# A change to a kernel

A Trainium2 kernel in Tile. Each change is traced through the code before it is run; then its result is given, and at the end why.

## The inputs

The reference program's inputs, by name, type and shape:

~~~text
x: float32 [4, 8, 512, 512]
L0_conv_Wq: float32 [512, 512]
L0_conv_bnq_g: float32 [512]
L0_conv_bnq_b: float32 [512]
L0_conv_bnq_m: float32 [512]
L0_conv_bnq_v: float32 [512]
L0_conv_Wk: float32 [512, 512]
L0_conv_bnk_g: float32 [512]
L0_conv_bnk_b: float32 [512]
L0_conv_bnk_m: float32 [512]
L0_conv_bnk_v: float32 [512]
L0_conv_Wv: float32 [512, 512]
L0_conv_bnv_g: float32 [512]
L0_conv_bnv_b: float32 [512]
L0_conv_bnv_m: float32 [512]
L0_conv_bnv_v: float32 [512]
L0_conv_Wp: float32 [512, 512]
L0_conv_bnp_g: float32 [512]
L0_conv_bnp_b: float32 [512]
L0_conv_bnp_m: float32 [512]
L0_conv_bnp_v: float32 [512]
L0_conv_bias_table: float32 [1023, 8]
L0_conv_gate_scale: float32 [512]
L0_conv_gate_shift: float32 [512]
L1_conv_w: float32 [8, 1, 13, 13]
L2_conv_weight: float32 [8, 8, 3, 3]
L2_conv_bias: float32 [8]
L3_conv_weight: float32 [8, 8, 3, 3]
L3_conv_bias: float32 [8]
~~~

## The kernel

This version passes the check below. Parts that the changes do not touch are left out, as marked.

~~~python
import math
from contextlib import ExitStack
import numpy as np
import concourse.bass as bass
import concourse.tile as tile
from concourse import bass_isa, mybir
from concourse._compat import with_exitstack
from concourse.masks import make_identity
F32 = mybir.dt.float32
BF16 = mybir.dt.bfloat16
F16 = mybir.dt.float16
F32R = mybir.dt.float32r
F8 = mybir.dt.float8e4
AF = mybir.ActivationFunctionType
ALU = mybir.AluOpType
AX = mybir.AxisListType
PSUM = bass.MemoryType.PSUM
P = 128
T, B, N, D, H = 4, 8, 512, 512, 8
DH = D // H
NC = N // P
SQ = 32
G = 4
PAIR = B // G
EPS = 1e-5
MAX_Q = 127.0
ROUND = 12582912.0
K1, R1 = 13, 6
PH, NV = 4, D // 4
# ... lines 30 to 32 left out
SHIFTS = 4
# ... lines 34 to 36 left out
OCT, QUAD = 8, 4
HALF, QP = P // 2, P // 4
W2_N = N // W2_ROWS
N_PREP = W2_N // 2 + 1
N_3 = W2_N // 2 + 1
LAG = 2
HN = N // 2
SPIKE = 2.0**-6
HEADS_HELD = 4
RING = W2_N + 2 * LAG + 5
BN = [f"L0_conv_bn{n}_{s}" for n in "qkvp" for s in "gbmv"]
COLS = BN + ["L0_conv_gate_scale", "L0_conv_gate_shift"]
# ... lines 49 to 63 left out
    def rows(n, first_out, slots):
        into = np.zeros((3, B, 2, n, n, B), np.float32)
        for o in range(n):
            for k in range(2):
                for i, row in enumerate(slots):
                    dy = row + k * n - (o + first_out) + 1
                    if 0 <= dy < 3:
                        into[dy, np.arange(B), k, o, i, np.arange(B)] = 1
        return into.reshape(3 * B, -1)
# ... lines 73 to 75 left out
def network(ctx: ExitStack, tc: tile.TileContext, i: dict, out: bass.AP):
# ... lines 77 to 80 left out
    const = ctx.enter_context(tc.tile_pool(name="const", bufs=1))
    small = ctx.enter_context(tc.tile_pool(name="small", bufs=2))
    block = const.tile([P, P], F32, name="block")
    nc.gpsimd.dma_start(block, i["c128"][:, :P])
    ident = const.tile([P, P], F32, name="ident")
    make_identity(nc, ident)
    n_half = PAIR * N * 2
    avg = const.tile([P, P], F32, name="avg")
    nc.vector.memset(avg, 1.0 / n_half)
    neg_half = const.tile([P, 4 * G], F32, name="neg_half")
# ... lines 91 to 93 left out
    ):
        mean, m2 = stats[:, :, :, 1], stats[:, :, :, 2]
        gs = [P, n_groups]
        buf = small.tile([P, n_groups, n], F32, tag="gbuf", name=f"gbuf_{name}", bufs=1)
        part_sum = small.tile(gs, F32, tag="gsum", name=f"gsum_{name}")
        m = small.tile(gs, F32, tag=f"gmean_{bufs}", name=f"gmean_{name}", bufs=bufs)
        r = small.tile(gs, F32, tag=f"grstd_{bufs}", name=f"grstd_{name}", bufs=bufs)
        masks = mask.unsqueeze(1).to_broadcast([P, n_groups, n]) if mask is not None else None
        def over_partitions(src):
            nc.vector.tensor_reduce(part_sum, src, AX.X, ALU.add)
            if share is not None:
                nc.vector.tensor_scalar_mul(part_sum, part_sum, share)
            yield
            ps = psum.tile(gs, F32, tag="misc", name=f"gps_{name}")
            nc.tensor.matmul(ps, lhsT=weights, rhs=part_sum, start=True, stop=True)
            yield
            return ps
# ... lines 111 to 127 left out
    def group_stats(*args, **kwargs):
        steps = group_steps(*args, **kwargs)
        while True:
            try:
                next(steps)
            except StopIteration as end:
                return end.value
    r1 = const.tile([P, G, T], F32, name="r1")
    mr1 = const.tile([P, G, T], F32, name="mr1")
    band1d = tc.dram_tile([K1_P, W1_OUT * B * SHIFTS * PH], F32, name="band1d")
    w_sum = const.tile([P, B], F32, name="w_sum")
    def norm1(g, psum):
        m, r = group_stats(
            st1[g].rearrange("p t b c k (h z) -> p t (b c k h) z", z=3), T, PAIR * NC * 4, None,
            avg, psum, f"x1_{g}", n_each=D // 4, share=0.5,
        )
        nc.vector.tensor_copy(r1[:, g, :], r)
        nc.vector.tensor_mul(mr1[:, g, :], m, r)
    first = ctx.enter_context(ExitStack())
    shared = first.enter_context(tc.tile_pool(name="shared", bufs=1))
    st1 = [shared.tile([P, T, PAIR, NC, 2, 6], F32, name=f"st1_{g}") for g in range(2)] * 2
# ... lines 149 to 152 left out
    def pool(name, bufs=1, **where):
        return tc.tile_pool(name=name, bufs=bufs, reuse_waits="tile", **where)
    late = ctx.enter_context(pool("late", side="right"))
    c_late = late.tile([P, P + G + 1], F32, name="c_late")
# ... lines 157 to 159 left out
    m2 = late.tile([P, T, G], F32, name="m2")
    r2 = late.tile([P, T, G], F32, name="r2")
    most = late.tile([P, G], F32, name="most")
# ... lines 163 to 167 left out
    with ExitStack() as s:
        ps_1 = s.enter_context(pool("ps_2", space=PSUM))
        st2 = s.enter_context(pool("st2")).tile(
# ... lines 171 to 192 left out
):
    nc = tc.nc
    half_scale = 0.5 / math.sqrt(D)
    def pool(name, bufs=1, **where):
        return s.enter_context(tc.tile_pool(name=name, bufs=bufs, **where))
    ps_mm = pool("ps_mm", 7, space=PSUM)
    ps_1 = pool("ps_1", space=PSUM)
    w_raw = shared.tile([P, 3, NC, D], F32, tag="raw", name="w_raw")
    w_sums = shared.tile([P, 3, 3, 2, HN], F32, tag="sums", name="w_sums")
    eye = shared.tile([K1_P, SHIFTS, M1], F32, name="eye")
    at_w = {"k": 0, "v": 1, "q": 2}
    tables = pool("tables", HEADS_HELD)
    spiking = pool("spiking")
    xqp = pool("xq0")
    x_raw = pool("x_raw", 3)
    wpool = pool("w0")
    c_kv = wpool.tile([P, 2, 2, HN], F32, name="c2_kv")
    c_q = wpool.tile([P, NC], F32, name="c2_q")
    values = wpool.tile([P, 3], F32, name="values")
    nc.vector.memset(values, 1.0)
    nc.vector.memset(values[:, :1], SPIKE)
    c_p = wpool.tile([P, D], F32, name="c2_p")
    wpT = [wpool.tile([P, NC, D], F32R, name=f"wp_{j}") for j in range(2)]
    cols = wpool.tile([P, len(COLS), NC], F32, name="cols")
    a_half = wpool.tile([P, 4, NC], F32, name="a_half")
    c_half = wpool.tile([P, 4, NC], F32, name="c_half")
    xp = pool("x0", 4)
    small0 = pool("s0", 4)
    x1p = pool("x1p", 3)
    state = pool("state")
    work = pool("work")
    def load_weights(n, engine):
        rows = i[f"wT_{n}"].rearrange("(q c a) e -> q a c e", c=NC, a=SQ)
        for q in range(P // SQ):
            engine.dma_start(w_raw[q * SQ : (q + 1) * SQ, at_w[n]], rows[q])
    nc.scalar.dma_start(cols.rearrange("p a b -> p (a b)"), i["cols"])
    bn = cols[:, :16, :].rearrange("p (n s) c -> p n s c", s=4)
    def batch_norms():
        neg_half = wpool.tile([P, 4, NC], F32, name="nh0")
# ... lines 232 to 245 left out
    def as_rows_of(cols, rows):
        n = cols.shape[1]
        ps = ps_1.tile([n, P], F32, tag="misc", name="ps_rows")
        nc.tensor.transpose(ps, cols, ident)
        nc.scalar.copy(rows[:n], ps)
        return rows[:n]
    def along_free(rows, j):
        n = rows.shape[0]
        ps = ps_mm.tile([P, D], F32, tag="mm", name="ps_free")
        for c in range(NC):
            at = NC * j + c
            nc.tensor.matmul(
                ps[:, c * P : (c + 1) * P], lhsT=ident[:n, at : at + 1].to_broadcast([n, P]),
                rhs=rows, start=c == 0, stop=True, skip_group_check=True,
            )
        return ps
    def phases(x):
        return x.rearrange("p (v g) -> p g v", g=PH)
    def scale_weights(n):
        j = "qkvp".index(n)
        scale = along_free(a_rows, j)
        for k in range(NC):
            w = w_raw[:, at_w[n], k, :]
            nc.vector.tensor_mul(w, w, scale)
    def shift_kv():
        for n in "kv":
            ps = along_free(c_rows, "qkv".index(n))
            nc.scalar.mul(c_kv[:, :, at_w[n], :], ps.rearrange("p (o e) -> p o e", o=2), 2.0)
    def w_quarter(i, o):
        return w_raw[:, :, 2 * i : 2 * i + 2, o * HN : (o + 1) * HN]
    w_of = {
        1: w_quarter(0, 0), 2: w_quarter(1, 0), 3: w_quarter(1, 1), 4: w_quarter(0, 1),
        5: w_sums[:, :, 0], 6: w_sums[:, :, 1], 7: w_sums[:, :, 2],
    }
    def sum_weights(first, end):
        cut = slice(first, end)
        b11, b21, b22, b12, t1, t2, t3 = (w_of[n][:, cut] for n in range(1, 8))
        nc.vector.tensor_sub(t3, b22, b12)
        nc.vector.tensor_sub(t1, b12, b11)
        nc.vector.tensor_sub(t2, b22, t1)
        nc.vector.tensor_sub(b12, b21, t2)
    n_h, n_u = N - 1, HN + P
    def split_bias():
        parts = tc.dram_tile([H, 3 * 3 * n_h], BF16, name="bias_parts")
        src = state.tile([3 * H, 2, n_h], F32, tag="h_o", name="bias_table")
        own, same = src[:, 0, :], src[:, 1, :]
        nc.vector.memset(same, 0.0)
        def rows(first):
            return bass.AP(i["table"].tensor, first * N // 2, [[2 * N - 1, H], [1, n_h]])
# ... lines 295 to 301 left out
        part = state.tile([3 * H, 3, n_h], BF16, tag="h_p", name="bias_part")
# ... lines 303 to 306 left out
        for x in range(3):
            nc.scalar.dma_start(
                bass.AP(
                    parts.tensor, parts.offset + x * 3 * n_h, [[9 * n_h, H], [n_h, 3], [1, n_h]]
                ),
                part[x * H : (x + 1) * H],
            )
        return parts
    held = {"x": [], "own": []}
    order = {n: [h for _ in range(B * T // 2) for h in range(H)] for n in held}
    def fetch(kind, n=1):
        first, n_x = (0, 1) if kind == "x" else (1, 2)
        for h in order[kind][:n]:
            table = tables.tile([P, n_x, 3, n_u], BF16, tag=f"t_{kind}", name=f"table_{kind}")
            nc.sync.dma_start(
                table.rearrange("p x z u -> p (x z) u"),
                bass.AP(
                    parts.tensor, parts.offset + (3 * h + first) * 3 * n_h,
                    [[1, P], [n_h, 3 * n_x], [1, n_u]],
                ),
            )
            held[kind].append(table)
        del order[kind][:n]
    def load_out(pool, tag, first, n):
        rows = []
        for k in range(first, first + n):
            rows.append(pool.tile([P, D], F32, tag=tag, name=f"wp32_{k}"))
            nc.scalar.dma_start(rows[-1], i["wT_p"][k * P : (k + 1) * P, :])
        return rows
    def prepare_out():
        wp_rows = load_out(x1p, "x1", 0, 2) + load_out(work, "so", 2, 1)
        gate_scale, gate_shift = cols[:, 16, :], cols[:, 17, :]
        scale_wp = work.tile([P, 2, D], F32, tag="so8", name="scale_wp")
        scale, wp = scale_wp[:, 0, :], scale_wp[:, 1, :]
        nc.scalar.copy(scale, along_free(a_rows, 3))
        shift = ps_1.tile([P, NC], F32, tag="misc", name="shift")
        for k in range(NC):
# ... lines 344 to 359 left out
            )
            nc.scalar.copy(wpT[0][:, k, :], wp)
            nc.vector.tensor_sub(wp, wp, wpT[0][:, k, :].bitcast(F32))
            nc.scalar.copy(wpT[1][:, k, :], wp)
        yield
        c = c_half[:, 3, :]
        nc.vector.tensor_sub(c, shift, bn[:, 3, 2, :])
        nc.vector.tensor_mul(c, c, a_half[:, 3, :])
        nc.vector.scalar_tensor_tensor(c, bn[:, 3, 1, :], 0.5, c, op0=ALU.mult, op1=ALU.add)
        yield
        own = as_rows_of(c, rows[:, 1])
        yield
        nc.scalar.mul(c_p.rearrange("p (g v) -> p g v", g=PH), phases(along_free(own, 0)), 2.0)
    def load_x(b, t, name):
        got = []
        for c in range(NC):
            xt = xp.tile([P, D], F32, tag="x", name=f"{name}_{b}_{t}_{c}")
            nc.sync.dma_start(xt, x_in[t, b, c * P : (c + 1) * P, :])
            got.append(xt)
        return got
    def load_last(b, t):
        tiles = [x_raw.tile([P, 2, N], F32, tag="x", name=f"xr_{b}_{t}_{c}") for c in range(2)]
        got = [tiles[c // 2][:, c % 2, :] for c in range(NC)]
        for c in range(NC):
            nc.sync.dma_start(got[c], x_in[t, b, c * P : (c + 1) * P, :])
        return got
    def load_quarters(b, t):
        xt = xqp.tile([P, N // SQ, P], F32, tag="xq", name=f"xq_{b}_{t}")
        rows = x_in[t, b].rearrange("(j s) (q f) -> q s j f", s=SQ, f=P)
        for q in range(P // SQ):
            nc.sync.dma_start(xt[q * SQ : (q + 1) * SQ], rows[q])
        return xt
    def as_rows(xt):
        flat = xt.rearrange("p j f -> p (j f)")
        return [flat[:, c * D : (c + 1) * D] for c in range(NC)]
    def count(xt, stats, pair):
        for c in range(NC):
            nc.vector.bn_stats(stats[:, pair, c, :], xt[c])
    def norm_of(g, t, stats):
        return group_stats(
            stats.rearrange("p b c (h z) -> p (b c h) z", z=3).unsqueeze(1), 1, PAIR * NC * 2,
            None, avg, ps_1, f"x0_{g}_{t}", bufs=2 * T + 1,
        )
    def new_stats(g, t):
        return small0.tile([P, PAIR, NC, 6], F32, tag="st0", name=f"st0_{g}_{t}")
    def neuron_o(ps, j, t, spikes):
        scale, most = half_scale * 2**t, float(2**t)
        h = h_of["o"][:, j, :]
        v = work.tile([P, N], F32, tag="v", name="v_o", bufs=2)
        if t == 0:
            nc.scalar.mul(v, ps, scale)
        else:
            nc.vector.scalar_tensor_tensor(v, ps, scale, h, op0=ALU.mult, op1=ALU.add)
        nc.vector.tensor_scalar(spikes, v, most, None, op0=ALU.is_ge, saturate=False)
        if t < T - 1:
            nc.vector.scalar_tensor_tensor(h, v, most, v, op0=ALU.is_lt, op1=ALU.mult)
    def new_spikes():
        return {
            "q": spiking.tile([P, NC, 2, N], F8, tag="q", name="q"),
            "v": spiking.tile([P, NC, H, 2, DH], F8, tag="v", name="v"),
            "both": spiking.tile([P, 2, H, 2, DH], F8, tag="both", name="both"),
            "kvb": [],
        }
    def product(kind, cc, x, n, ps, start=False):
        w, x = w_of[n], x[n]
        for kk in range(2):
            if kind == "kv":
                mm = nc.tensor.matmul(
                    ps, lhsT=x[:, kk, cc * P : (cc + 1) * P], rhs=w[:, :2, kk, :],
                    start=start and kk == 0, stop=kk == 1, skip_group_check=True,
                )
        for c in range(2) if kind == "q" else ():
            for kk in range(2):
                mm = nc.tensor.matmul(
                    ps[:, c, :], lhsT=w[:, 2, kk, c * P : (c + 1) * P], rhs=x[:, kk, :],
                    start=start and c == 0 and kk == 0, stop=kk == 1, skip_group_check=True,
                )
        return mm.ins
    def unit(kind, cc, n, got):
        t = steps[n][1]
        two = t % 2
        x = xns[n]
        def new(name):
            return ps_mm.tile([P, 2, HN], F32, tag="mm", name=f"ps_{kind}_{name}")
        def of(half, o):
            if kind == "kv":
                c = 2 * half + cc
                spikes = (
                    got["k"][:, c, o * HN : (o + 1) * HN], got["v"][:, c, 4 * o : 4 * o + 4, two, :]
                )
                return h_of["kv"][:, c, o], c_kv[:, o], spikes
            c = c_q[:, 2 * o : 2 * o + 2].unsqueeze(2).to_broadcast([P, 2, HN])
            cut = slice(half * HN, (half + 1) * HN)
            return h_of["q"][:, o, half], c, got["q"][:, 2 * o : 2 * o + 2, two, cut]
        def evict(ps, half, o):
            h, c, spikes = of(half, o)
            v = work.tile([P, 2, HN], F32, tag="v", name=f"v_{kind}", bufs=2)
            op = nc.vector.scalar_tensor_tensor(
                v, c if t == 0 and half == 0 else h, 0.5, ps, op0=ALU.mult, op1=ALU.add
            )
            potentials.append(op.ins)
            if kind == "kv":
                for own, out in zip(
                    (v[:, 0, :], v[:, 1, :].rearrange("p (h e) -> p h e", e=DH)), spikes
                ):
                    one = values[:, :1].to_broadcast([P, HN])
                    if out.ndim == 3:
                        one = one.rearrange("p (h e) -> p h e", e=DH)
                    nc.vector.scalar_tensor_tensor(
                        out, own, 1.0, one, op0=ALU.is_ge, op1=ALU.mult, saturate=False
                    )
            else:
                nc.vector.scalar_tensor_tensor(
                    spikes, v, 1.0, values[:, 1:].unsqueeze(2).to_broadcast([P, 2, HN]),
                    op0=ALU.is_ge, op1=ALU.mult, saturate=False,
                )
            if t == T - 1:
                return
            nc.vector.scalar_tensor_tensor(h, v, 1.0, v, op0=ALU.is_lt, op1=ALU.mult)
            if kind == "kv":
                nc.gpsimd.tensor_add(h, h, c)
        def mul(ps, n, start=False):
            return product(kind, cc, x, n, ps, start)
        a = new("a")
        yield mul(a, 1, True)
        g = new("g")
        mul(g, 7, True)
        b = new("b")
        seeds.append(nc.scalar.copy(b, a).ins)
        twice = work.tile([P, 2, HN], F32, tag="twice", name="twice")
        nc.scalar.mul(twice, g, 2.0)
        for o in range(2):
            h, c, _ = of(1, o)
            nc.gpsimd.tensor_add(h, c if t == 0 else h, twice)
        yield
        mul(b, 6)
        yield
        e = new("e")
        seeds.append(nc.scalar.copy(e, b).ins)
        mul(a, 2)
        evict(a, 0, 0)
        yield
        mul(b, 5)
        yield
        f = new("f")
        seeds.append(nc.scalar.copy(f, b).ins)
        mul(e, 4)
        evict(f, 1, 1)
        evict(e, 1, 0)
        yield
        mul(b, 3)
        evict(b, 0, 1)
        yield
    def shift_q(n):
        if 0 <= n <= last and steps[n][1] < T - 1:
            for c in range(NC):
                h = h_of["q"][:, c // 2, :, c % 2, :]
                nc.scalar.activation(h, h, AF.Identity, bias=c_q[:, c : c + 1])
    def add_halves(got, t):
        v, two, i16 = got["v"], t % 2, mybir.dt.int16
        nc.vector.tensor_tensor(
            got["both"][:, :, :, two, :].bitcast(i16), v[:, :2, :, two, :].bitcast(i16),
            v[:, 2:, :, two, :].bitcast(i16), op=ALU.add,
        )
    def keys_values(got, t):
        k, v, two = got["k"], got["v"], t % 2
        kv = ps_mm.tile([P, NC, P], F32, tag="mm", name="ps_kv")
# ... lines 527 to 533 left out
        kvb = spiking.tile([P, NC, P], F16, tag="kvb", name="kvb", bufs=2)
        nc.vector.tensor_mul(kvb, kv, block.unsqueeze(1).to_broadcast([P, NC, P]))
        got["kvb"].append(kvb)
    def attend(got, t):
        q = got["q"]
        v, both = got["v"], got["both"]
        spikes = work.tile([P, NC, 2, N], F8, tag="so8", name="so8")
        common, own, final = {}, {}, {}
        def biased(out, src, h, table, start):
            for c in range(2):
                u = P * c
                for z in range(3):
                    nc.tensor.matmul(
                        out, lhsT=src[:, c, h].rearrange("p t e -> p (t e)"),
                        rhs=table[:, z, u : u + HN],
                        start=start and c == 0 and z == 0, stop=c == 1 and z == 2,
                        skip_group_check=True,
                    )
        def shared_part(j):
            common[j] = ps_mm.tile([P, 2, HN], F32, tag="mm", name="ps_x")
            for two in range(2):
                table = held["x"].pop(0)
                biased(common[j][:, two, :], both, 2 * j + two, table[:, 0], two == 0)
            if 2 * j + HEADS_HELD < H:
                fetch("x", 2)
        def seed(h):
            own[h] = ps = ps_mm.tile([P, 2, HN], F32, tag="mm", name="ps_own")
            nc.scalar.copy(
                ps, common[h // 2][:, h % 2, :].unsqueeze(1).to_broadcast([P, 2, HN])
            )
        def own_part(h):
            ps = own[h]
            table = held["own"].pop(0)
            biased(ps[:, 1, :], v[:, 2:], h, table[:, 0], False)
            biased(ps[:, 0, :], v[:, :2], h, table[:, 1], False)
            if h + HEADS_HELD < H:
                fetch("own")
        def move(h):
            j, two = divmod(h, 2)
            if two == 0:
                final[j] = [ps_mm.tile([P, N], F32, tag="mm", name=f"ps_f{a}") for a in range(2)]
            rows = own.pop(h).rearrange("p a n -> p (a n)")
            for a in range(2):
                nc.scalar.copy(
                    final[j][a][two * DH : (two + 1) * DH, :], rows[a * DH : (a + 1) * DH, :]
                )
        def finish(j):
            ps = final.pop(j)
            for a in range(2):
                nc.tensor.matmul(
                    ps[a], lhsT=got["kvb"][a][:, j, :], rhs=q[:, j, a, ::-1], start=False, stop=True,
                    skip_group_check=True,
                )
                neuron_o(ps[a], j, t + a, spikes[:, j, a, :])
# ... lines 588 to 591 left out
        for j in range(NC):
# ... lines 593 to 601 left out
            finish(j)
        return spikes
    def project_out(so, c, xt, b, t):
        dst = x1d[t][b]
        last = D + 2 * R1 - 1
        ps = ps_mm.tile([P, D], F32, tag="mm", name="ps_out")
        late = b == B - 1 and t >= T - 2
        pool_, tag, n_bufs = (x_raw, "sums", 3) if late else (work, "so", 1)
        tokens = pool_.tile([P, NC, P], F32R, tag=tag, name="so", bufs=n_bufs)
        with tc.issue_after(placed[-1]) if placed and not late else ExitStack():
            nc.scalar.copy(tokens, so[:, :, t % 2, ::-1][:, :, c * P : (c + 1) * P])
        for k in range(NC):
            for z in range(2):
                nc.tensor.matmul(
                    ps, lhsT=tokens[:, k, :], rhs=wpT[z][:, k, :],
                    start=k == 0 and z == 0, stop=k == NC - 1 and z == 1,
                )
        h = h_of["p"][:, c, :]
        v = work.tile([P, D], F32, tag="v", name="v_p", bufs=2)
        if x1_last and c < 3:
            x1 = x1_last[0][:, c]
        else:
            x1 = x1p.tile([P, PH, X1_U], F32, tag="x1", name=f"x1s_{b}_{t}_{c}")
        by_phase = phases(xt)
        halves = []
        for z in range(2):
            f, u = (2 * z + R1) % PH, (2 * z + R1) // PH
            two = slice(2 * z, 2 * z + 2)
            halves.append((two, x1[:, f : f + 2, u : u + NV]))
            with tc.issue_after(seeds[-1]):
                op = nc.scalar.copy(halves[z][1], by_phase[:, two, :])
        placed.append(op.ins)
        nc.vector.scalar_tensor_tensor(
            v, c_p if t == 0 else h, 0.5, ps, op0=ALU.mult, op1=ALU.add
        )
        for z, (two, own) in enumerate(halves):
            nc.vector.scalar_tensor_tensor(
                own, v.rearrange("p (g v) -> p g v", g=PH)[:, two, :], 1.0, own,
                op0=ALU.is_ge, op1=ALU.add,
            )
            nc.vector.bn_stats(st1[b // PAIR][:, t, b % PAIR, c, z, :], own)
        if t < T - 1:
            nc.vector.scalar_tensor_tensor(h, v, 1.0, v, op0=ALU.is_lt, op1=ALU.mult)
            nc.gpsimd.tensor_add(h, h, c_p)
        for f in range(PH):
            right = D + R1 + (f - R1 - D) % PH
            for first, end, mirror in ((f, R1, 2 * R1), (right, last + 1, 2 * (last - R1))):
                n = len(range(first, end, PH))
                u, fm, um = first // PH, (mirror - first) % PH, (mirror - first) // PH
                nc.gpsimd.tensor_copy(
                    x1[:, f, u : u + n], x1[:, fm, um - n + 1 : um + 1][:, ::-1]
                )
        flat = x1.rearrange("p f u -> p (f u)")
        at = R1 + c * P
        nc.gpsimd.dma_start(dst[at : at + P, :], flat)
        for n in range(R1):
            if c == 0:
                nc.sync.dma_start(dst[n : n + 1, :], flat[R1 - n : R1 - n + 1, :])
            if c == NC - 1:
                row = P - 1 - R1 + n
                nc.sync.dma_start(dst[X1_R - 1 - n : X1_R - n, :], flat[row : row + 1, :])
    steps = [(b, t) for b in range(B) for t in range(T)]
    last = len(steps) - 1
    norms, xs, xns, due = {}, {}, {}, []
    potentials, seeds, placed, x1_last = [], [], [], []
    def statistics(g, t, pair, xt, later=False):
        key = g, t
        if pair == 0:
            norms[key] = new_stats(g, t)
        count(xt, norms[key], pair)
        if pair == PAIR - 1:
            if later:
                due.append(key)
            else:
                settle(key)
    def settle(key):
        m, r = norm_of(*key, norms[key])
        shift = small.tile([P, 1], F32, tag="shift", name=f"shift_{key[0]}_{key[1]}")
        nc.vector.scalar_tensor_tensor(shift, m, -1.0, r, op0=ALU.mult, op1=ALU.mult)
        norms[key] = shift, r
    small = pool("norms", 2 * T + 1)
    def normalise(n):
        if n <= last:
            b, t = steps[n]
            shift, r = norms[b // PAIR, t]
            if n == 0:
                flat = xs[n].rearrange("p j f -> p (j f)")
                nc.vector.tensor_scalar(flat, flat, r, shift, op0=ALU.mult, op1=ALU.add)
                return
            for xt in as_rows(xs[n]):
                nc.scalar.activation(xt, xt, AF.Identity, bias=shift, scale=r)
    def transpose(n, i):
        if n <= last:
            got = x_raw.tile([P, 2, N], F32, tag="x", name="x_raw")
            for k in range(2):
                at = (2 * i + k) * SQ
                nc.vector.transpose(
                    got[:, k, :].rearrange("p (j s) -> p j s", s=SQ), xs[n][:, :, at : at + SQ]
                )
            xns.setdefault(n, {}).update(
                {(1, 2)[i]: got[:, :, :HN], (7, 4)[i]: got[:, :, HN:]}
            )
            if i == 1:
                del xs[n]
    def sum_x(n, part):
        if n <= last:
            x, eng = xns[n], nc.gpsimd
            if part == 0:
                x[5], x[6], x[3] = (
                    x_raw.tile([P, 2, HN], F32, tag="sums", name=f"x_sum{k}") for k in (1, 2, 4)
                )
                eng.tensor_add(x[5], x[7], x[4])
                eng.tensor_sub(x[7], x[1], x[7])
            else:
                eng.tensor_sub(x[6], x[5], x[1])
                eng.tensor_sub(x[3], x[2], x[6])
    def load(n):
        if n <= last:
            xs[n] = load_quarters(*steps[n])
    def next_group(n):
        g, j = divmod(n + 1, PAIR * T)
        if g + 1 < G:
            t, pair = divmod(j, PAIR)
            statistics(g + 1, t, pair, load_x((g + 1) * PAIR + pair, t, "xs"), later=True)
    def start_layer1():
        band = shared.tile([K1_P, W1_OUT, B, SHIFTS, PH], F32, tag="sums", name="band1")
        nc.sync.dma_start(band.rearrange("p r c s o -> p (r c s o)"), band1d)
        x = shared.tile([K1_P, W1_N, X1_U], F32, tag="raw", name="x1_0_0")
        load_image(nc, x, x1d[0][0])
        bt = shared.tile([K1_P, SHIFTS, M1], F32, name="bt_0_0")
        image_bands(nc, bt, band, 0, r1[:, 0, 0:1], eye)
        return band, eye, x, bt
    h_of = {
        "kv": state.tile([P, NC, 2, 2, HN], F32, tag="h_kv", name="h_kv"),
        "q": state.tile([P, 2, 2, 2, HN], F32, tag="h_q", name="h_q"),
    }
    some = state.tile([1, D], BF16, tag="h_p", name="some")
    nc.vector.memset(some, 1.0)
    for _ in range(7):
        nc.tensor.matmul(
            ps_mm.tile([P, D], F32, tag="mm", name="ps_set"), lhsT=some[:, :P], rhs=some,
            start=True, stop=True,
        )
    normed = batch_norms()
    rows = work.tile([P, 2, P], F32, name="rows")
    a_rows = as_rows_of(a_half.rearrange("p n c -> p (n c)"), rows[:, 0])
    c_rows = as_rows_of(c_half[:, :3, :].rearrange("p n c -> p (n c)"), rows[:, 1])
    with tc.issue_after(normed):
        load(0)
        statistics(0, 0, 0, as_rows(xs[0]))
        statistics(0, 0, 1, load_x(1, 0, "xs"))
        for n in "vkq":
            load_weights(n, nc.sync)
    normalise(0)
    transpose(0, 0)
# ... lines 757 to 762 left out
    def all_units(n):
        for kind, cc in (("kv", 0), ("kv", 1), ("q", 0)):
            if n <= last:
                yield from unit(kind, cc, n, spikes)
            else:
                for _ in range(7):
                    yield
    outs = (3, 6, 10, 13)
    for n in range(last + 3):
        done = n - 2
        if done >= 0:
            b, t = steps[done]
            residual = load_last(b, t) if done == last else load_x(b, t, "xr")
            if done == last:
                x1_last.append(xqp.tile([P, 3, PH, X1_U], F32, tag="xq", name="x1_last"))
            if done % 2 == 0:
                so = attend(spikes, t)
            if done == last - 1:
                head = start_layer1()
        if n <= last:
            if n % 2 == 0:
                spikes = new_spikes()
            spikes["k"] = spiking.tile([P, NC, D], F8, tag="k", name="k")
            g, j = divmod(n, PAIR * T)
            if n > 0:
                load(n + 1)
# ... lines 789 to 797 left out
        if n == 1:
            preparing = prepare_out()
            banding = bands1(tc, i, band1d, w_sum, eye, ps_1, state)
        for slot, op in enumerate(all_units(n)):
            if done >= 0 and slot in outs:
                c = outs.index(slot)
                project_out(so, c, residual[c], b, t)
            if n == 0 and slot == 0:
                first = op
                shift_kv()
            if n == 0 and slot == 3:
                with tc.issue_after(first), tc.issue_after(potentials[0]):
                    load(1)
                    statistics(0, 1, 0, as_rows(xs[1]))
                    statistics(0, 1, 1, load_x(1, 1, "xs"))
# ... lines 813 to 815 left out
            if n == 0 and slot == 7:
                with tc.issue_after(potentials[1]), tc.issue_after(seeds[0]):
                    parts = split_bias()
                    next_group(-1)
# ... lines 820 to 848 left out
        if n == 1:
            for name in "op":
                h_of[name] = state.tile([P, NC, N], F32, tag=f"h_{name}", name=f"h_{name}")
    return head
def bands1(tc, i, band1d, w_sum, eye, psum, state):
# ... lines 854 to 856 left out
    scratch = state.tile([P, 2 * P + B * n_w + PH * n_p + B], F32, tag="h_p", name="bands1")
    at = 0
    def part(n_part, n):
        nonlocal at
        at += n
        return scratch[:n_part, at - n : at]
# ... lines 863 to 876 left out
    rest = band1d.rearrange("p (r m) -> p r m", r=W1_OUT)
    nc.scalar.dma_start(rest, zeros.unsqueeze(1).to_broadcast([K1_P, W1_OUT, P]))
    yield
    ps = psum.tile([n_p, P], F32, tag="misc", name="ps_band")
# ... lines 881 to 894 left out
    ps = psum.tile([P, B], F32, tag="misc", name="ps_sum")
    nc.tensor.matmul(ps, lhsT=zeros[:K1, :], rhs=rows, start=True, stop=True)
    nc.vector.tensor_copy(w_sum, ps)
def load_image(nc, xt, src):
    row, n_half = PH * X1_U, W1_N // 2
    for w0 in (0, n_half):
        nc.sync.dma_start(
            xt[:, w0 : w0 + n_half, :],
            bass.AP(
                src.tensor, src.offset + w0 * W1_OUT * row,
                [[X1_U, K1_P], [W1_OUT * row, n_half], [1, X1_U]],
            ),
        )
def image_bands(nc, bt, band, b, r, eye):
    for z in range(SHIFTS):
        split = [x.rearrange("p (r o) -> p r o", o=PH) for x in (bt[:, z, :], eye[:, z, :])]
        nc.vector.scalar_tensor_tensor(
            split[0], band[:, :, b, z, :], r[:K1_P], split[1], op0=ALU.mult, op1=ALU.add
        )
class Layer1:
# ... lines 915 to 928 left out
    def image(self, g, b, t, off):
# ... lines 930 to 934 left out
        else:
            xt = self.xp.tile([K1_P, W1_N, X1_U], F32, tag="x", name=f"x1_{b}_{t}")
            load_image(nc, xt, self.x1d[t][b])
            bt = self.bp.tile([K1_P, SHIFTS, M1], F32, tag="bt", name=f"bt_{b}_{t}")
            image_bands(nc, bt, self.band, b, self.r1[:, g, t : t + 1], self.eye)
        xo = self.op.tile([P, n_half // N_PS1, N_PS1 * NV], F32, tag="xo", name=f"xo1_{b}_{t}")
        for a in range(n_half // N_PS1):
            ps = self.ps_c.tile([P, N_PS1 * NV], F32, tag="conv", name="ps_conv1")
# ... lines 943 to 974 left out
    def group(self, g):
        nc = self.nc
        n_a = W1_N // 2 // N_PS1
        self.ends[g] = [
            self.bp.tile([P, T, PAIR, n_a], F32, tag=name, name=f"{name}_{g}") for name in ("hi", "lo")
        ]
        for b in range(g * PAIR, (g + 1) * PAIR):
            off = self.bp.tile([P, T], F32, tag="off", name=f"off_{b}")
# ... lines 983 to 1016 left out
def weights23(tc, i, pool, early, ps_1, ident, inside):
    nc = tc.nc
    def col(name, n=1):
        return pool.tile([P, n], F32, name=name)
# ... lines 1021 to 1023 left out
    into = early["x"].tile([P, 2, D], F32, tag="x", name="into2")
    into2 = into.rearrange("p n d -> p (n d)")[:n_taps, :n2]
    nc.scalar.dma_start(into2, i["c24"][:, :n2])
    parts = early["y"].tile([P, 2, D], F32, tag="y", name="parts")
# ... lines 1028 to 1038 left out
    def banded(into, taps, n, band, name):
        size, n_c = n * B, taps.shape[1]
        for k in range(2):
            ps = ps_1.tile([P, n, n_c], F32, tag="misc", name=f"ps_{name}")
# ... lines 1043 to 1054 left out
    band3 = pool.tile([P, 2, 4, QP], F32, name="band3")
    banded(into3, w3, QUAD, band3, "band3")
    w["band3"] = band3[:, :, :3, :]
    w["sum3"] = pool.tile([P, 2, QP], F32, name="sum3")
# ... lines 1059 to 1061 left out
    wall = early["y"].tile([P, 2, D], F32, tag="y", name="wall")
# ... lines 1063 to 1071 left out
    w["band2"] = band2 = pool.tile([P, 3, 3, HALF], BF16, name="band2")
    banded(into2, w2, OCT, band2, "band2")
    nc.vector.tensor_scalar_mul(band2[:, 2], band2[:, 0], inside)
    w["xq"] = [pool.tile([P, 2, PH + 2, NV], BF16, name=f"xq_{j}") for j in range(3)]
    for xq in w["xq"]:
        nc.gpsimd.memset(xq, 0.0)
    w["st3"] = [pool.tile([P, W2_N, 6], F32, name=f"st3_{j}") for j in range(2)]
    w["sums"] = [pool.tile([P, 2, W2_N], F32, name=f"sums_{j}") for j in range(2)]
# ... lines 1080 to 1085 left out
):
# ... lines 1087 to 1090 left out
    wpool = s.enter_context(pool("w2", 2))
    one = wpool.tile([P, 1], F32, name="most_1")
    nc.vector.tensor_reduce(one, most, AX.X, ALU.max)
    ps = ps_1.tile([1, P], F32, tag="misc", name="ps_most")
    nc.tensor.transpose(ps, one, ident)
    top = wpool.tile([1, 1], F32, name="top")
# ... lines 1097 to 1099 left out
    ones = wpool.tile([1, P], F32, name="ones_1")
    nc.vector.memset(ones, 1.0)
    ps = ps_1.tile([P, 1], F32, tag="misc", name="ps_top")
    nc.tensor.matmul(ps, lhsT=ones, rhs=top, start=True, stop=True)
    sx = wpool.tile([P, 1], F32, name="sx")
# ... lines 1105 to 1107 left out
    for mine, src in ((w["m"], m2), (w["r"], r2)):
        own = wpool.tile([P, T, G], F32, tag="own", name="own")
# ... lines 1110 to 1115 left out
    x3 = s.enter_context(pool("x3")).tile([P, RING, PH + 2, NV], F32, name="x3")
    free, slots, edged = list(range(RING)), {}, set()
    ahead, ready = {}, {}
    def rows_of(t, row, n, n_p):
        src = x2d[t]
        return bass.AP(
            src.tensor, src.offset + row * B * D, [[D, n_p], [W2_ROWS * B * D, n], [1, D]]
        )
    def load(t, p):
        ahead[t, p] = xt = early["x"].tile([P, 2, D], F32, tag="x", name=f"x2_{t}_{p}")
        first = 2 * p * W2_ROWS
        if p in (0, N_PREP - 1):
            nc.gpsimd.memset(xt[QP:HALF, 0, :], 0.0)
        if p == N_PREP - 1:
            nc.sync.dma_start(xt[HALF - B : HALF, :1, :], rows_of(t, first - 1, 1, B))
            return
        for a in range(2):
            end = (a + 1) * HALF
            nc.sync.dma_start(
                xt[a * HALF : end - B, :, :], rows_of(t, first + a * OCT, 2, HALF - B)
            )
            j = 1 if p == 0 and a == 0 else 0
            nc.sync.dma_start(
                xt[end - B : end, j:, :],
                rows_of(t, first + a * OCT - 1 + j * W2_ROWS, 2 - j, B),
            )
    def part_of(p):
        return (slice(QP, HALF), slice(0, 1)) if p == N_PREP - 1 else (slice(0, P), slice(0, 2))
    def tiles_apart(t, p):
        tiles = part_of(p)[1]
        return [slice(j, j + 1) for j in range(2)] if (t, p) == (0, 0) else [tiles]
    def normalise(t, p):
        own = part_of(p)[0]
        x = ahead.pop((t, p))
        y = early["y"].tile([P, 2, D], F32, tag="y", name="y2")
        for j in tiles_apart(t, p):
            op = nc.scalar.activation(
                y[own, j, :], x[own, j, :], AF.Identity, bias=w["mr"][own, t : t + 1],
                scale=w["r"][own, t : t + 1],
            )
        if p < N_PREP - 1:
            for a in range(2):
                end = (a + 1) * HALF
                nc.scalar.dma_start(
                    x[end - B : end, :, :],
                    rows_of(t, 2 * p * W2_ROWS + (a + 1) * OCT - 1, 2, B),
                )
        ready[t, p] = x, y
        return op.ins
    def quantise(t, p):
        x, y = ready[t, p]
        own, n = part_of(p)
# ... lines 1168 to 1179 left out
    def per(t):
        return 4 if t == 0 else 2
    def token(weights, at):
        ps = ps_1.tile([P, 1], F32, tag="misc", name="token")
        own = weights[at:, :]
        nc.tensor.matmul(
            ps[: P - at, :], lhsT=own, rhs=own[:, :1], start=True, stop=True,
            tile_position=(at, 0),
        )
    def products2(ps, t, k, dx, last):
        halves = [slice(a * HALF, (a + 1) * HALF) for a in range(2)]
        for a, half in enumerate(halves):
# ... lines 1192 to 1204 left out
    def layer2(t, p):
        for k in (2 * p, 2 * p + 1) if p < N_PREP - 1 else (W2_N,):
            if k < W2_N:
                open2[k] = ps_2.tile([P, D], F32, tag="conv2", name="ps_conv2")
# ... lines 1209 to 1222 left out
    def evict2(t, k, ps):
        x = ready[t, k // 2][0][:, k % 2, :]
        slots[t, k] = free.pop(0)
        own = x3[:, slots[t, k], :, :]
# ... lines 1227 to 1234 left out
        if summed:
            square = wpool.tile([P, D], BF16, tag="square", name="square")
# ... lines 1237 to 1244 left out
    def norm3(t):
# ... lines 1246 to 1263 left out
        zero = wpool.tile([P, 1], F32, tag="zero", name="zero")
        pad = wpool.tile([P, PH + 2, NV], F32, tag="pad", name="pad")
        band = wpool.tile([P, 2, 3, QP], F32, tag="band", name="band_t")
        const = wpool.tile([P, 1], F32, tag="const", name="const")
        def padding(m):
            nc.vector.tensor_sub(zero, m, w["b2"])
            nc.gpsimd.tensor_copy(
                pad.rearrange("p g v -> p (g v)"), zero.to_broadcast([P, (PH + 2) * NV])
            )
# ... lines 1273 to 1278 left out
        scaled = wpool.tile([P, 1], F32, tag="scaled", name="scaled")
# ... lines 1280 to 1282 left out
        ps = ps_1.tile([P, 1], F32, tag="misc", name="ps_const")
# ... lines 1284 to 1292 left out
    def banks3(i):
        got, first_low = [], QUAD * (N_3 - 2) + 2
        if i < N_3 - 1:
            first = QUAD * (i - 1) + 2
            got.append([(q, c) for c, q in enumerate(range(first, first + QUAD)) if q >= -1])
        k = N_3 - 2 + i
        got.append([(QUAD * k + c, c) for c in range(QUAD) if QUAD * k + c >= first_low])
        return got
    def quad_of(t, q):
        k, g = divmod(q, QUAD)
        if 0 <= k < W2_N:
            return x3[g * QP : (g + 1) * QP, slots[t, k]], g
        return norms[t][3][g * QP : (g + 1) * QP], g
    def edge(t, i):
        zero = norms[t][0]
        for quads in banks3(i):
            for q, _ in quads:
                for k in (q // QUAD, (q + 1) // QUAD):
                    if 0 <= k < W2_N and (t, k) not in edged:
                        edged.add((t, k))
                        flat = x3[:, slots[t, k]].rearrange("p g v -> p (g v)")
                        n = (PH + 2) * NV
                        nc.gpsimd.tensor_copy(flat[:, 0 : n : n - 1], zero.to_broadcast([P, 2]))
# ... lines 1316 to 1318 left out
        for ps, quads in zip(banks, banks3(i)):
# ... lines 1320 to 1330 left out
    def layer3(n):
        t, i = divmod(n, N_3)
        if n < T * N_3:
# ... lines 1334 to 1336 left out
            open3[n] = [
                space.tile([P, D], F32, tag=tag, name=f"ps_{tag}") for _ in banks3(i)
# ... lines 1339 to 1349 left out
    def evict3(t, i, banks):
        const = norms[t][2]
        for ps, quads in zip(banks, banks3(i)):
            o = early["o"].tile([P, D], F32, tag="o", name="o3")
# ... lines 1354 to 1398 left out
def kernel(**inputs):
# ... lines 1400 to 1404 left out
    arrays = {
# ... lines 1406 to 1412 left out
        "b2": np.tile(a["L2_conv_bias"], W2_ROWS)[:, None],
        "b3": np.tile(a["L3_conv_bias"], W2_ROWS)[:, None],
# ... lines 1415 to 1420 left out
    aps = {
        k: nc.dram_tensor(f"in_{k}", v.shape, F32, kind="ExternalInput").ap()
        for k, v in arrays.items()
    }
    out = nc.dram_tensor("out_0", (T, B, N, D), F32, kind="ExternalOutput").ap()
# ... lines 1426 to 1430 left out
~~~

## The check

Each version is built for the chip and then run in the instruction-level simulator with its race detector on. The run must end, and the outputs must be finite and agree with the reference within bounds. A version can fail by a data race, a semaphore race, a deadlock, NaN or inf, wrong values, a read of memory that it has not written, or a refusal by the build. The simulator fills memory that was never written with NaN and refuses most reads of bytes that still belong to an earlier tile. Tile gives a tile its slot at its first write; tiles of one tag take their slots in the order in which the code first writes them, while other ready work may be reordered; a deadlock over slots is found when the kernel is built.

## Change 1, to the kernel above

~~~diff
--- before.py
+++ after.py
@@ -206,12 +206,12 @@
     xqp = pool("xq0")
     x_raw = pool("x_raw", 3)
     wpool = pool("w0")
-    c_kv = wpool.tile([P, 2, 2, HN], F32, name="c2_kv")
+    c_kv = wpool.tile([P, 2, HN], F32, name="c_kv")
+    c_step = wpool.tile([3 * SQ, 2, HN], BF16, name="c_step")
+    share = wpool.tile([3 * SQ, P], BF16, name="share")
+    nc.vector.memset(share, 1.0 / SQ)
     c_q = wpool.tile([P, NC], F32, name="c2_q")
-    values = wpool.tile([P, 3], F32, name="values")
-    nc.vector.memset(values, 1.0)
-    nc.vector.memset(values[:, :1], SPIKE)
-    c_p = wpool.tile([P, D], F32, name="c2_p")
+    c_p = wpool.tile([P, D], F32, name="c_p")
     wpT = [wpool.tile([P, NC, D], F32R, name=f"wp_{j}") for j in range(2)]
     cols = wpool.tile([P, len(COLS), NC], F32, name="cols")
     a_half = wpool.tile([P, 4, NC], F32, name="a_half")
@@ -268,9 +268,18 @@
             w = w_raw[:, at_w[n], k, :]
             nc.vector.tensor_mul(w, w, scale)
     def shift_kv():
+        rest = state.tile([3 * SQ, 2, HN], F32, tag="h_o", name="c_rest")
         for n in "kv":
-            ps = along_free(c_rows, "qkv".index(n))
-            nc.scalar.mul(c_kv[:, :, at_w[n], :], ps.rearrange("p (o e) -> p o e", o=2), 2.0)
+            ps = along_free(c_rows, "qkv".index(n)).rearrange("p (o e) -> p o e", o=2)
+            nc.scalar.copy(c_kv[:, at_w[n], :], ps[:, 0])
+            nc.vector.tensor_sub(
+                rest[:, at_w[n], :], ps[: 3 * SQ, 1], c_kv[: 3 * SQ, at_w[n], :]
+            )
+        for z in range(3):
+            for q in [slice(0, 3 * SQ)] if z == 0 else [slice(r * SQ, (r + 1) * SQ) for r in range(z, 3)]:
+                nc.gpsimd.tensor_copy(c_step[q], rest[q])
+                if z < 2:
+                    nc.gpsimd.tensor_sub(rest[q], rest[q], c_step[q])
     def w_quarter(i, o):
         return w_raw[:, :, 2 * i : 2 * i + 2, o * HN : (o + 1) * HN]
     w_of = {
@@ -312,13 +321,13 @@
                 part[x * H : (x + 1) * H],
             )
         return parts
-    held = {"x": [], "own": []}
+    held, fetched = {"x": [], "own": []}, []
     order = {n: [h for _ in range(B * T // 2) for h in range(H)] for n in held}
     def fetch(kind, n=1):
         first, n_x = (0, 1) if kind == "x" else (1, 2)
         for h in order[kind][:n]:
             table = tables.tile([P, n_x, 3, n_u], BF16, tag=f"t_{kind}", name=f"table_{kind}")
-            nc.sync.dma_start(
+            op = nc.sync.dma_start(
                 table.rearrange("p x z u -> p (x z) u"),
                 bass.AP(
                     parts.tensor, parts.offset + (3 * h + first) * 3 * n_h,
@@ -326,6 +335,7 @@
                 ),
             )
             held[kind].append(table)
+            fetched.append(op.ins)
         del order[kind][:n]
     def load_out(pool, tag, first, n):
         rows = []
@@ -369,7 +379,7 @@
         yield
         own = as_rows_of(c, rows[:, 1])
         yield
-        nc.scalar.mul(c_p.rearrange("p (g v) -> p g v", g=PH), phases(along_free(own, 0)), 2.0)
+        nc.scalar.copy(c_p.rearrange("p (g v) -> p g v", g=PH), phases(along_free(own, 0)))
     def load_x(b, t, name):
         got = []
         for c in range(NC):
@@ -447,50 +457,51 @@
                 spikes = (
                     got["k"][:, c, o * HN : (o + 1) * HN], got["v"][:, c, 4 * o : 4 * o + 4, two, :]
                 )
-                return h_of["kv"][:, c, o], c_kv[:, o], spikes
+                return h_of["kv"][:, c, o], None, spikes
             c = c_q[:, 2 * o : 2 * o + 2].unsqueeze(2).to_broadcast([P, 2, HN])
             cut = slice(half * HN, (half + 1) * HN)
             return h_of["q"][:, o, half], c, got["q"][:, 2 * o : 2 * o + 2, two, cut]
         def evict(ps, half, o):
             h, c, spikes = of(half, o)
+            if t > 0:
+                c = h
+            elif half == 1:
+                c = twice[0] if kind == "kv" else h
             v = work.tile([P, 2, HN], F32, tag="v", name=f"v_{kind}", bufs=2)
-            op = nc.vector.scalar_tensor_tensor(
-                v, c if t == 0 and half == 0 else h, 0.5, ps, op0=ALU.mult, op1=ALU.add
-            )
+            if c is None:
+                op = nc.vector.tensor_copy(v, ps)
+            else:
+                op = nc.vector.scalar_tensor_tensor(v, c, 0.5, ps, op0=ALU.mult, op1=ALU.add)
             potentials.append(op.ins)
             if kind == "kv":
                 for own, out in zip(
                     (v[:, 0, :], v[:, 1, :].rearrange("p (h e) -> p h e", e=DH)), spikes
                 ):
-                    one = values[:, :1].to_broadcast([P, HN])
-                    if out.ndim == 3:
-                        one = one.rearrange("p (h e) -> p h e", e=DH)
-                    nc.vector.scalar_tensor_tensor(
-                        out, own, 1.0, one, op0=ALU.is_ge, op1=ALU.mult, saturate=False
+                    op = nc.vector.tensor_scalar(
+                        out, own, 1.0, SPIKE, op0=ALU.is_ge, op1=ALU.mult, saturate=False
                     )
             else:
-                nc.vector.scalar_tensor_tensor(
-                    spikes, v, 1.0, values[:, 1:].unsqueeze(2).to_broadcast([P, 2, HN]),
-                    op0=ALU.is_ge, op1=ALU.mult, saturate=False,
-                )
-            if t == T - 1:
-                return
-            nc.vector.scalar_tensor_tensor(h, v, 1.0, v, op0=ALU.is_lt, op1=ALU.mult)
-            if kind == "kv":
-                nc.gpsimd.tensor_add(h, h, c)
+                op = nc.vector.tensor_scalar(
+                    spikes, v, 1.0, None, op0=ALU.is_ge, saturate=False
+                )
+            if t < T - 1:
+                nc.vector.scalar_tensor_tensor(h, v, 1.0, v, op0=ALU.is_lt, op1=ALU.mult)
         def mul(ps, n, start=False):
             return product(kind, cc, x, n, ps, start)
+        twice = []
         a = new("a")
-        yield mul(a, 1, True)
+        if kind == "kv":
+            nc.scalar.copy(a, c_kv)
+        yield mul(a, 1, kind == "q")
         g = new("g")
         mul(g, 7, True)
         b = new("b")
         seeds.append(nc.scalar.copy(b, a).ins)
-        twice = work.tile([P, 2, HN], F32, tag="twice", name="twice")
-        nc.scalar.mul(twice, g, 2.0)
-        for o in range(2):
+        twice.append(work.tile([P, 2, HN], F32, tag="twice", name="twice"))
+        nc.scalar.mul(twice[0], g, 2.0)
+        for o in range(2) if t > 0 or kind == "q" else ():
             h, c, _ = of(1, o)
-            nc.gpsimd.tensor_add(h, c if t == 0 else h, twice)
+            nc.gpsimd.tensor_add(h, c if t == 0 else h, twice[0])
         yield
         mul(b, 6)
         yield
@@ -500,6 +511,10 @@
         evict(a, 0, 0)
         yield
         mul(b, 5)
+        if kind == "kv":
+            nc.tensor.matmul(
+                b, lhsT=share, rhs=c_step, start=False, stop=True, skip_group_check=True
+            )
         yield
         f = new("f")
         seeds.append(nc.scalar.copy(f, b).ins)
@@ -610,14 +625,14 @@
         tokens = pool_.tile([P, NC, P], F32R, tag=tag, name="so", bufs=n_bufs)
         with tc.issue_after(placed[-1]) if placed and not late else ExitStack():
             nc.scalar.copy(tokens, so[:, :, t % 2, ::-1][:, :, c * P : (c + 1) * P])
+        nc.scalar.copy(ps, c_p)
         for k in range(NC):
             for z in range(2):
                 nc.tensor.matmul(
                     ps, lhsT=tokens[:, k, :], rhs=wpT[z][:, k, :],
-                    start=k == 0 and z == 0, stop=k == NC - 1 and z == 1,
+                    start=False, stop=k == NC - 1 and z == 1, skip_group_check=True,
                 )
         h = h_of["p"][:, c, :]
-        v = work.tile([P, D], F32, tag="v", name="v_p", bufs=2)
         if x1_last and c < 3:
             x1 = x1_last[0][:, c]
         else:
@@ -631,9 +646,11 @@
             with tc.issue_after(seeds[-1]):
                 op = nc.scalar.copy(halves[z][1], by_phase[:, two, :])
         placed.append(op.ins)
-        nc.vector.scalar_tensor_tensor(
-            v, c_p if t == 0 else h, 0.5, ps, op0=ALU.mult, op1=ALU.add
-        )
+        v = work.tile([P, D], F32, tag="v", name="v_p", bufs=2)
+        if t == 0:
+            nc.vector.tensor_copy(v, ps)
+        else:
+            nc.vector.scalar_tensor_tensor(v, h, 0.5, ps, op0=ALU.mult, op1=ALU.add)
         for z, (two, own) in enumerate(halves):
             nc.vector.scalar_tensor_tensor(
                 own, v.rearrange("p (g v) -> p g v", g=PH)[:, two, :], 1.0, own,
@@ -642,7 +659,6 @@
             nc.vector.bn_stats(st1[b // PAIR][:, t, b % PAIR, c, z, :], own)
         if t < T - 1:
             nc.vector.scalar_tensor_tensor(h, v, 1.0, v, op0=ALU.is_lt, op1=ALU.mult)
-            nc.gpsimd.tensor_add(h, h, c_p)
         for f in range(PH):
             right = D + R1 + (f - R1 - D) % PH
             for first, end, mirror in ((f, R1, 2 * R1), (right, last + 1, 2 * (last - R1))):
@@ -705,7 +721,7 @@
                 del xs[n]
     def sum_x(n, part):
         if n <= last:
-            x, eng = xns[n], nc.gpsimd
+            x, eng = xns[n], nc.vector
             if part == 0:
                 x[5], x[6], x[3] = (
                     x_raw.tile([P, 2, HN], F32, tag="sums", name=f"x_sum{k}") for k in (1, 2, 4)
@@ -752,6 +768,7 @@
         statistics(0, 0, 1, load_x(1, 0, "xs"))
         for n in "vkq":
             load_weights(n, nc.sync)
+    shift_kv()
     normalise(0)
     transpose(0, 0)
     transpose(0, 1)
@@ -785,7 +802,8 @@
             spikes["k"] = spiking.tile([P, NC, D], F8, tag="k", name="k")
             g, j = divmod(n, PAIR * T)
             if n > 0:
-                load(n + 1)
+                with tc.issue_after(fetched[-1]) if n % 2 == 0 else ExitStack():
+                    load(n + 1)
             if j == 2 and g > 0:
                 norm1(g - 1, ps_1)
             if g == 0 and 0 < n < T - 1:
@@ -804,7 +822,6 @@
                 project_out(so, c, residual[c], b, t)
             if n == 0 and slot == 0:
                 first = op
-                shift_kv()
             if n == 0 and slot == 3:
                 with tc.issue_after(first), tc.issue_after(potentials[0]):
                     load(1)
~~~

### Trace

1. Diff, hunk by hunk.
 - Pool `w0`: `c_kv` shrinks to [P,2,HN]. `c_step` [96,2,HN] BF16 and `share` [96,P] BF16 are new, and `values` goes.
 - `shift_kv`: `rest` is new in `state` under tag `h_o`. It fills `c_kv` from the o=0 half and splits the o=1 minus o=0 difference into three bf16 parts.
 - `fetch`: records its DMA in `fetched`.
 - `prepare_out`: `c_p` loses its factor 2.
 - `unit`/`evict`: the kv bias enters through PSUM (`a` seeded, `b` stepped), and thresholds become `tensor_scalar`.
 - `project_out`: `ps` is seeded with `c_p` and no matmul starts.
 - `sum_x`: moves from GpSimd to Vector.
 - Calls: `shift_kv()` moves before `normalise(0)`, and `load(n + 1)` gets an issue edge on even n.

2. Does `c_step` hold what `share` expects? z=0 has q=0:96: `c_step` = bf16(rest), then rest minus it. z=1 has r=1,2: rows 32:64 and 64:96 get the second part, and rest is reduced. z=2 has r=2: rows 64:96 get the third part. So quadrants 0, 1 and 2 hold high, middle and low parts. `share` is 1/32, exact in bf16, and 32 rows of each part sum to that part, so the K=96 matmul yields high+middle+low. Every one of the 96 rows of both operands is written.

3. Are these operands legal? `tensor_sub(rest, ps[:96,1], c_kv[:96])` has one PSUM input, all starting at partition 0. GpSimd touches only SBUF `rest` and `c_step`, and each core reads only partitions it wrote. The Trainium skill's page on GPSIMD warns about reads of another core's partitions; the slices start at multiples of 32 with the same slice on input and output, so none occur. The matmul has bf16 on both sides and 512 fp32 columns, one bank.

4. Does the `h_o` slot conflict? Order of first writes: `c_rest` (setup), `bias_table` (n=0, slot 7), `h_o` (n=2, in `attend`). With one buffer each waits for the previous one's readers. `rest`'s last reader is a GpSimd copy at setup that depends on nothing later. Size 2 KiB is below h_o's 8 KiB.

5. Is `c_kv` written before its first read? `shift_kv()` runs after `c_rows` is defined and before unit 0. The loop covers k (at_w 0) and v (at_w 1), the two rows that `rhs=w[:, :2, kk, :]` produces, so `nc.scalar.copy(a, c_kv)` matches shapes. `c_rows` lives in `rows[:, 1]`, rewritten only in `prepare_out` at n=1, after these reads.

6. Does the bias reach each quarter once? With c0 and c1 for o=0,1:
 - a = c0+P1+P2, evicted (0,0).
 - b = copy of a taken after P1 = c0+P1, then +P6. e = copy of b, +P4, evicted (1,0) with c0.
 - b +P5 + step gives c1. f = copy of b, evicted (1,1). b +P3 evicted (0,1) with c1.
 `mul(a, 2)` comes after `copy(b, a)`, so b lacks P2, as before. All four are right, and dropping `tensor_add(h, h, c)` balances it: earlier 0.5·(h+2c) = 0.5h+c.

7. What does t=0 kv read? half 0: `c` is None, so `tensor_copy(v, ps)`. half 1: `twice[0]`, 0.5·(2g)=g. `h` is not read and is first written by the `is_lt` op. At t=1, `h` is read for half 0, and `tensor_add(h, h, twice[0])` covers both half-1 quarters. For q at t=0, half 1 reads h = c_q + twice and half 0 reads c_q, as before. The list `twice` is filled before the first evict.

8. Does the `twice` slot (bufs=1) lock? It now lives until `evict(e,1,0)` at t=0. The next unit's `nc.scalar.mul` waits for that Vector op, which waits for `mul(e,4)` and the earlier `copy(e,b)`. All are earlier in the code; no cycle.

9. Written bits: `a` and `ps_out` now take engine-written data and then matmuls without start. The Trainium skill's PSUM page says engine writes neither set nor clear the bits, and that a matmul adds only where the bit is set. Who set them? Seven full-width `ps_set` matmuls are issued over the 7 buffers of tag `mm`. After them `along_free` clears at c=0 and then writes all four 128-column pieces, leaving 512 set. The kv start matmul of `g` covers the whole bank. q starts at c=0, kk=0 and then writes c=1. `biased` does the same over both halves of `common`. `keys_values` is partly left out, so its tile cannot be followed; but `b`, `e` and `final` already rotate over the same banks and need set bits. That seven tiles take seven distinct banks is not printed, though that is what the set-up is for.

10. `project_out`: is `c_p` ready and in the right order? It is written in (g v) order from `phases`, the same order in which `v` and `h` are read, and was formerly added to this same `ps`. First read is at n=2, `prepare_out` starts at n=1; its driving lines are left out, but the old code needed `c_p` in the same call. t=0: v=ps. t>0: 0.5h+ps. `h` is first written at t=0. 

11. Can the earlier allocation of `ps_out` deadlock? Its first write is now a copy that needs only `c_p`, while `tokens` waits behind `placed[-1]`, itself behind an earlier `seeds[-1]`. All of these precede it in code. At slot 3 the live tiles are b and e; with ps_out three of seven banks. At slots 6, 10 and 13 the count is no higher than a unit's own few tiles plus one. Room remains.

12. Does `fetched[-1]` exist? n=2 is the first even n above 0, and there done=0 runs `attend`, whose `shared_part` fetches. The list is filled. Both DMAs are on sync. The last fetch waits for table readers of the current attend, and those use spikes of steps n-2 and n-1, never xq of n+1. No loop back.

13. `sum_x` on Vector: SBUF operands all at partition 0, in place for x[7] with identical patterns. Its `sums` slots wait for matmuls of the previous step. Could a Vector instruction block evicts those matmuls need? The slot is given only once the readers are placed, so the evicts they need can precede it. Call sites are left out partly; nothing printed closes a cycle.

14. Thresholds: `tensor_scalar(out, own, 1.0, SPIKE, is_ge, mult)` yields 0 or 2^-6, as the product with `values` did; q yields 0 or 1. Shapes: `out` [P,4,64] against `own` rearranged to (h e), equal. No printed line still names `values`. Rounding shifts are of fp32 size, though spikes near threshold could flip.

15. Space in `w0`: -2048 +1024 +256 bytes, minus `values`; it shrinks.

16. Weighing: no fault is found on any schedule. The riskiest new access is the matmul onto ScalarE-seeded `a` without start; the `for _ in range(7)` set-up closes it. Residual risks are rounding flips and unseen call sites. The forecast is a pass.

Verdict before the run: it passes the check (chance of passing: 82 in 100).

### Result

The version passed the check. It also gave the right result on a Trainium2 chip.

## Why change 1 passed

A near version read memory that it had not written, or went out of bounds:

~~~text
RuntimeError: Attempt to read data for sbuf tensor c_kv_143 (id: 18) accessed memory that's uninitialized
~~~

From that version to this one:

~~~diff
--- before.py
+++ after.py
@@ -769,4 +769,5 @@
         for n in "vkq":
             load_weights(n, nc.sync)
+    shift_kv()
     normalise(0)
     transpose(0, 0)
@@ -822,5 +823,4 @@
             if n == 0 and slot == 0:
                 first = op
-                shift_kv()
             if n == 0 and slot == 3:
                 with tc.issue_after(first), tc.issue_after(potentials[0]):
~~~

The easiest place to break was the first read of `c_kv`. In the kernel before the change its first read was `nc.gpsimd.tensor_add(h, c if t == 0 else h, twice)`, which runs between the first yield and the second; `evict(a, 0, 0)` read it later, before the fourth. So `shift_kv()` at `n == 0 and slot == 0`, after the first yield, came in time.

The change adds `nc.scalar.copy(a, c_kv)` before `yield mul(a, 1, kind == "q")`. `all_units(n)` is a generator: its code up to the first yield runs before the loop body sees slot 0. With `shift_kv()` left in that body, the copy is traced ahead of any write of `c_kv`. No earlier writer exists to depend on, and the near version stopped with `sbuf tensor c_kv_143 ... uninitialized`.

Here `shift_kv()` stands before `normalise(0)`, after `c_rows` is built, and writes both halves of `c_kv` through `at_w` 0 and 1. The two versions differ in that placement alone. The rule, that Tile takes a dependency on accesses already traced and so the write must come first in code, rests on the code and the message; the per-instruction tracking of tile accesses agrees with it.

The trace in hindsight. Step 5 decided it: `shift_kv()` runs "before unit 0". It did not spell out that the first read precedes the slot 0 body.

Step 3 is false: "each core reads only partitions it wrote". The 0:96 instructions give rows 32:64 to cores 2 and 3; for `rest[q]` starting at 32, cores 0 and 1 read what those wrote. At 64:96 the writers are cores 4 and 5, the readers 0 and 1. The Trainium skill's GPSIMD page asks for a semaphore wait there; Tile's tracking likely supplies it. The instructions were not shown.

The pass and the correct chip result settle the doubts on seven distinct banks (step 9), `sum_x` order (13) and rounding (14) for the runs made. Steps 9, 10 and 13 leaned partly on left-out lines.

To carry over. When a change makes a generator read a buffer before its first yield, check that the buffer's writer is called before the generator is first advanced, not in the body of the loop that consumes it.
